# A change to a kernel

A Trainium2 kernel in Tile. Each change is traced through the code before it is run; then its result is given, and at the end why.

## The inputs

From the reference program:

~~~python
kernel_name = 'mk_conv_preact_d4_conv_nhwc96_26d54a'
~~~

The reference program's inputs, by name, type and shape:

~~~text
x: float32 [8, 48, 48, 96]
L0_conv_in_proj_w: float32 [384, 96]
L0_conv_conv_w: float32 [192, 1, 3, 3]
L0_conv_conv_b: float32 [192]
L0_conv_x_proj_weight: float32 [4, 38, 192]
L0_conv_dt_projs_weight: float32 [4, 192, 6]
L0_conv_dt_projs_bias: float32 [4, 192]
L0_conv_A_logs: float32 [768, 16]
L0_conv_Ds: float32 [768]
L0_conv_out_norm_w: float32 [192]
L0_conv_out_norm_b: float32 [192]
L0_conv_out_proj_w: float32 [96, 192]
L1_conv_in_proj_w: float32 [384, 96]
L1_conv_conv_w: float32 [192, 1, 3, 3]
L1_conv_conv_b: float32 [192]
L1_conv_x_proj_w: float32 [4, 48, 192]
L1_conv_dt_proj_w: float32 [4, 192, 16]
L1_conv_dt_proj_b: float32 [4, 192]
L1_conv_A_logs: float32 [768, 16]
L1_conv_Ds: float32 [768]
L1_conv_ln_gamma: float32 [192]
L1_conv_ln_beta: float32 [192]
L1_conv_out_proj_w: float32 [96, 192]
L2_conv_in_proj_w: float32 [384, 96]
L2_conv_conv_w: float32 [192, 1, 3, 3]
L2_conv_conv_b: float32 [192]
L2_conv_x_proj_w: float32 [4, 38, 192]
L2_conv_dt_proj_w: float32 [4, 192, 6]
L2_conv_dt_proj_b: float32 [4, 192]
L2_conv_A_logs: float32 [768, 16]
L2_conv_Ds: float32 [768]
L2_conv_out_norm_g: float32 [192]
L2_conv_out_norm_b: float32 [192]
L2_conv_out_proj_w: float32 [96, 192]
L3_conv_in_proj_w: float32 [96, 384]
L3_conv_conv_w: float32 [192, 1, 3, 3]
L3_conv_conv_b: float32 [192]
L3_conv_x_proj_w: float32 [192, 38]
L3_conv_dt_proj_w: float32 [6, 192]
L3_conv_dt_proj_b: float32 [192]
L3_conv_A_log: float32 [192, 16]
L3_conv_D_skip: float32 [192]
L3_conv_out_proj_w: float32 [192, 96]
L3_conv_ln_g: float32 [192]
L3_conv_ln_b: float32 [192]
~~~

## The kernel

This version passes the check below. Parts that the changes do not touch are left out, as marked.

~~~python
from contextlib import ExitStack
import concourse.bass as bass
import concourse.tile as tile
from concourse import mybir
from concourse._compat import with_exitstack
F32 = mybir.dt.float32
BF16 = mybir.dt.bfloat16
AF = mybir.ActivationFunctionType
ALU = mybir.AluOpType
ENGINES = (
    mybir.EngineType.PE, mybir.EngineType.DVE, mybir.EngineType.Activation,
    mybir.EngineType.Pool, mybir.EngineType.SP,
)
P = 128
NB, H, W, DM = 8, 48, 48, 96
L = H * W
DIN = 192
NS = 16
NLAYER = 4
NPAIR = NB // 2
RANKS = (6, 16, 6, 6)
GROUP = 3
GN_EPS = 1e-5
LN_EPS = 1e-5
DECAY_EPS = 1e-12
LOG_ZERO = -104.0
EDGE = 4 * W
QUAD = 4
PAIRED = NS // 2
ROWS = 10
CHUNKS = [(r * W, min(ROWS, H - r) * W) for r in range(0, H, ROWS)]
NCH = len(CHUNKS)
BANK = 512
SCAN = 16 * W
SCANS = [(s, min(SCAN, L - s)) for s in range(0, L, SCAN)]
EROWS = 3
ECHUNKS = [(r * W, min(EROWS, H - r) * W) for r in range(0, H, EROWS)]
C_CONVW, C_CONVB, C_DTB, C_ALOG, C_D, C_G, C_B = 0, 9, 10, 14, 78, 82, 83
NPAR = 84
def nx(rank):
    return 2 * rank + 4 * NS
def weight_columns(rank):
    o, at = {}, 0
    for name, n in (
        ("inw", 2 * DIN),
        ("xp", 2 * 2 * nx(rank)),
        ("dtw", 4 * DIN),
        ("outw", 2 * DM),
        ("par", 2 * NPAR),
    ):
        o[name] = (at, at + n)
        at += n
    return o, at
@with_exitstack
def ss2d_layers_kernel(ctx: ExitStack, tc: tile.TileContext, x_in, consts, weights, out):
    nc = tc.nc
    cpool = ctx.enter_context(tc.tile_pool(name="const", bufs=1))
    wpool = ctx.enter_context(tc.tile_pool(name="w", bufs=2))
    dpool = ctx.enter_context(tc.tile_pool(name="diag", bufs=1))
    upool = ctx.enter_context(tc.tile_pool(name="u", bufs=4))
    ddpool = ctx.enter_context(tc.tile_pool(name="dd", bufs=2))
    ypool = ctx.enter_context(tc.tile_pool(name="y", bufs=1))
    rpool = ctx.enter_context(tc.tile_pool(name="brow", bufs=2))
    cbpool = ctx.enter_context(tc.tile_pool(name="cb", bufs=9))
    bbpool = ctx.enter_context(tc.tile_pool(name="bb", bufs=3))
    apool = ctx.enter_context(tc.tile_pool(name="da", bufs=4))
    capool = ctx.enter_context(tc.tile_pool(name="carry", bufs=2))
    gnpool = ctx.enter_context(tc.tile_pool(name="gn", bufs=3))
    tmp = ctx.enter_context(tc.tile_pool(name="tmp", bufs=3))
    sm1 = ctx.enter_context(tc.tile_pool(name="sm1", bufs=1))
    sm2 = ctx.enter_context(tc.tile_pool(name="sm2", bufs=2))
    dram = ctx.enter_context(tc.tile_pool(name="dram", bufs=2, space=bass.MemoryType.DRAM))
    pacc = ctx.enter_context(tc.tile_pool(name="pacc", bufs=1, space=bass.MemoryType.PSUM))
    pb = ctx.enter_context(tc.tile_pool(name="pb", bufs=2, space=bass.MemoryType.PSUM))
    psum = ctx.enter_context(tc.tile_pool(name="psum", bufs=2, space=bass.MemoryType.PSUM))
    nc.scalar.preload_act_table_set("natural_log_exp_and_others")
    cst = cpool.tile([P, 2 * P + DM], F32, name="cst")
    nc.sync.dma_start(cst, consts)
    ident = cst[:, 0:P]
    mean_w = cst[:, P : 2 * P]
    group_w = cst[0:DM, 2 * P : 2 * P + DM]
    ones = cpool.tile([P, 1], F32, name="ones")
    nc.gpsimd.memset(ones, 1.0)
    minus = cpool.tile([P, 1], F32, name="minus")
    nc.gpsimd.memset(minus, -1.0)
    ln_eps = cpool.tile([P, 1], F32, name="ln_eps")
    nc.gpsimd.memset(ln_eps, LN_EPS)
    gn_eps = cpool.tile([P, 1], F32, name="gn_eps")
    nc.gpsimd.memset(gn_eps, GN_EPS)
    faded = cpool.tile([P, NPAIR * 12], F32, name="faded")
    decay_eps = cpool.tile([P, 1], F32, name="decay_eps")
    nc.gpsimd.memset(decay_eps, DECAY_EPS)
    PARTS = 3
    NR = PARTS * NS
    pick = cpool.tile([2 * NR, 2, NS], BF16, name="pick")
    sel = cpool.tile([P, 2, NS], F32, name="sel")
# ... lines 97 to 105 left out
    unit = cpool.tile([P, 64], BF16, name="unit")
    nc.gpsimd.memset(unit, 0.0)
    nc.gpsimd.memset(unit[0:1], 1.0)
    unit_row = cpool.tile([P, 1], BF16, name="unit_row")
    nc.gpsimd.memset(unit_row, 1.0)
    twin = cpool.tile([P, 64], F32, name="twin")
    nc.vector.tensor_add(twin, ident[:, 0:64], ident[:, 64:P])
    mine = cpool.tile([P, 2], F32, name="mine")
# ... lines 114 to 116 left out
    off = cpool.tile([P, P], F32, name="off")
    nc.scalar.activation(off, mean_w, AF.Copy, scale=-1.0)
    off_2 = cpool.tile([P, 2, P], F32, name="off_2")
    off_22 = cpool.tile([P, P], F32, name="off_22")
# ... lines 121 to 123 left out
    centre = cpool.tile([P, P], F32, name="centre")
    nc.vector.tensor_add(centre, ident, off)
    centre_22 = cpool.tile([P, P], F32, name="centre_22")
    nc.vector.tensor_add(centre_22, ident, off_22)
    nc.scalar.activation(less, ident, AF.Copy, scale=-1.0)
    minus_group = cpool.tile([DM, DM], F32, name="minus_group")
    nc.scalar.activation(minus_group, group_w, AF.Copy, scale=-1.0)
    class Layer:
        def __init__(self, l):
            self.l = l
            self.rank = r = RANKS[l]
            self.nx = nx(r)
            cols, n = weight_columns(r)
            wt = wpool.tile([P, n], F32, name=f"w_{l}", tag="w")
            nc.sync.dma_start(wt, weights[l])
            part = {k: wt[:, a:b] for k, (a, b) in cols.items()}
            self.inw = part["inw"][0:DM]
            self.xp = part["xp"].rearrange("p (t f m) -> p t f m", t=2, f=2)
            self.dtw = part["dtw"].rearrange("p (k d) -> p k d", k=4)
            self.outw = part["outw"].rearrange("p (t c) -> p t c", t=2)
            self.par = part["par"].rearrange("p (t c) -> p t c", t=2)
            self.diag = None
        def derive(self):
            l = self.l
            self.outw_2 = wpool.tile([P, 2, DM], F32, name=f"outw2_{l}", tag="outw2")
# ... lines 149 to 153 left out
            self.a = wpool.tile([P, 2, 4 * NS], F32, name=f"a_{l}", tag="a")
# ... lines 155 to 157 left out
            self.a2 = wpool.tile([P, 2, 2, 4, PAIRED], F32, name=f"a2_{l}", tag="a2")
            a = self.a.rearrange("p t (k n) -> p t k n", n=NS)
            for g in range(2):
                for h in range(2):
                    for t in range(2):
                        nc.sync.dma_start(
                            self.a2[64 * h : 64 * h + 64, t, g],
                            a[64 * g : 64 * g + 64, t, :, PAIRED * h : PAIRED * h + PAIRED],
                        )
            yield
            self.amax = wpool.tile([P, 2, 4], F32, name=f"amax_{l}", tag="amax")
# ... lines 169 to 172 left out
            self.dsum = wpool.tile([P, 2], F32, name=f"dsum_{l}", tag="dsum")
# ... lines 174 to 177 left out
            self.skip = wpool.tile([P, 2, P], F32, name=f"skip_{l}", tag="skip")
# ... lines 179 to 182 left out
            self.diag = dpool.tile([P, 2, 9, P], F32, name=f"diag_{self.l}", tag="diag")
# ... lines 184 to 191 left out
        def column(self, t, c):
            return self.par[:, int(t == 2), c : c + 1]
# ... lines 194 to 196 left out
    def x_store(l, p):
        if (l, p) not in xs:
            xs[l, p] = dram.tile([2, DM, L], F32, name=f"xs_{l}_{p}", tag=f"xs{p}")
        return xs[l, p]
    def silu(o, i, **kw):
        with tc.issue_after(nc.scalar.activation(o, i, AF.Silu, **kw).ins):
            nc.scalar.preload_act_table_set("natural_log_exp_and_others")
    def bank():
        return psum.tile([P, BANK], F32, name="ps", tag="ps")
    def ends(z):
        return z.rearrange("... (a m) -> ... a m", m=EDGE)[..., 0 : L // EDGE : L // EDGE - 1, :]
    place = {"tiles": 3}
    GATED, READY = "gated", "ready"
    def prologue(l, p, short=False, first=False):
        ly = layers[l]
        gn = gnpool.tile([DM, 2, 2], F32, name=f"gn_{l}_{p}", tag="gn")
        xd = dram.tile([2, 2, ly.nx, L], F32, name=f"xd_{l}_{p}", tag=f"xd{ly.rank}")
        xb = dram.tile([2, 2, PARTS, 2, NS, L], BF16, name=f"xb_{l}_{p}", tag="xb")
        u = [None, None, None]
        state[l, p] = {"gn": gn, "xd": xd, "xb": xb, "u": u}
        src = x_store(l, p)
        def padded(name):
            pad = tmp.tile([P, H + 2, W + 2], F32, name=name, tag="tmp")
            nc.gpsimd.memset(pad[:, 0 : H + 2 : H + 1, :], 0.0)
            nc.gpsimd.memset(pad[:, 1 : H + 1, 0 : W + 2 : W + 1], 0.0)
            return pad
        def convolve(pad, t):
            while place["tiles"] < t and not first:
                yield GATED
            u[t] = upool.tile([P, L], F32, name=f"u_{l}_{p}_{t}", tag="u")
            for c0, m in CHUNKS:
                r0, nr = c0 // W, m // W
                ps = bank()
# ... lines 230 to 250 left out
        for b in range(2):
            x = tmp.tile([DM, L], F32, name=f"x_{l}_{p}_{b}", tag="tmp")
            if l == 0:
                loaded = []
                def load(c0, m):
                    ld = sm2.tile([P, 4, DM], F32, name="ld", tag="ld")
                    nc.sync.dma_start(
                        ld[: m // 4],
                        x_in[2 * p + b, c0 : c0 + m, :].rearrange("(q j) c -> q j c", j=4),
                    )
                    loaded.append(ld)
                load(*CHUNKS[0])
                load(*CHUNKS[1])
                for _ in range(3):
                    yield
                for i, (c0, m) in enumerate(CHUNKS):
                    q, ld = m // 4, loaded[i]
                    ps = bank()
                    for j in range(4):
                        nc.tensor.transpose(
                            ps[0:DM, j * q : (j + 1) * q], ld[:q, j, :], ident[:q, :q]
                        )
                    yield True
                    nc.scalar.copy(
                        x[:, c0 : c0 + m].rearrange("c (q j) -> c j q", j=4),
                        ps[0:DM, :m].rearrange("c (j q) -> c j q", j=4),
                    )
                    if i + 2 < NCH:
                        load(*CHUNKS[i + 2])
                    yield
                nc.sync.dma_start(src[b], x)
            else:
                nc.sync.dma_start(x, src[b])
            for _ in range(4):
                yield
            st = sm1.tile([DM, NCH, 6], F32, name="st", tag="st")
            for i, (c0, m) in enumerate(CHUNKS):
                nc.vector.bn_stats(st[:, i, :], x[:, c0 : c0 + m])
                if i % 2 == 1:
                    yield
            mv = sm1.tile([DM, 2], F32, name="mv", tag="mv")
            nc.vector.bn_aggr(mv, st.rearrange("p a b -> p (a b)"))
            yield
            ps = bank()
            nc.tensor.matmul(ps[0:DM, 0:1], minus_group, mv[:, 0:1], start=True, stop=True)
            yield True
            mg = sm1.tile([DM, 1], F32, name="mg", tag="mg")
            nc.scalar.copy(mg, ps[0:DM, 0:1])
            dv = sm1.tile([DM, 1], F32, name="dv", tag="dv")
            nc.scalar.activation(dv, mv[:, 0:1], AF.Square, bias=mg)
            nc.scalar.activation(dv, dv, AF.Identity, bias=mv[:, 1:2])
            yield
            ps = bank()
            nc.tensor.matmul(ps[0:DM, 0:1], group_w, dv, start=True, stop=True)
            yield True
            scale, shift = gn[:, b, 0:1], gn[:, b, 1:2]
            nc.scalar.activation(scale, ps[0:DM, 0:1], AF.Ln, bias=gn_eps[0:DM])
# ... lines 308 to 312 left out
            q0 = 64 * b
            for c0, m in CHUNKS:
                r0, nr = c0 // W, m // W
                rows = slice(1 + r0, 1 + r0 + nr)
                ps = bank()
                nc.tensor.matmul(
# ... lines 319 to 337 left out
        yield from convolve(pad2, 2)
        def later(i, held, f, *args):
            steps.setdefault(i, []).append((held, f, args))
        def parts_of(o, ph, b, src, dst, rows, m):
            got = {}
            def fetch():
                got["raw"] = raw = sm1.tile([P, L // 4], F32, name="raw", tag="raw")
                for d in range(2):
                    nc.sync.dma_start(raw[rows * d : rows * d + rows, :m], src(d))
            def part_0():
                got["parts"] = parts = sm1.tile([P, PARTS, L // 4], BF16, name="parts", tag="parts")
                nc.scalar.copy(parts[: 2 * rows, 0, :m], got["raw"][: 2 * rows, :m])
            def rest_0():
                raw, at = got["raw"], slice(0, 2 * rows)
                nc.gpsimd.tensor_sub(raw[at, :m], raw[at, :m], got["parts"][at, 0, :m])
            def part_1():
                nc.scalar.copy(got["parts"][: 2 * rows, 1, :m], got["raw"][: 2 * rows, :m])
            def part_2():
                parts, at = got["parts"], slice(0, 2 * rows)
                nc.gpsimd.tensor_sub(parts[at, 2, :m], got["raw"][at, :m], parts[at, 1, :m])
            def store():
                for d in range(2):
                    nc.sync.dma_start(dst(d), got["parts"][rows * d : rows * d + rows, :, :m])
            for i, f in ((0, fetch), (3, part_0), (4, rest_0), (7, part_1), (8, part_2), (11, store)):
                later(o + i, False, f)
        def project(ps, ph, b, half, z, o):
            q = slice(64 * b, 64 * b + 64)
            w = ly.xp[:, 0, ph, :] if half == 0 else ly.xp[q, 1, ph, :]
            z = z(u[b]) if half == 0 else z(u[2])[q]
            nc.tensor.matmul(ps[: ly.nx, o], w, z, start=(half == 0), stop=(half == 1))
        def x_projection(i, ph, b):
            o, got = 15 * i, {}
            def put(ps, c0, m):
                if "xt" not in got:
                    got["xt"] = tmp.tile([ly.nx, L], F32, name=f"xt_{l}_{p}_{ph}_{b}", tag="tmp")
                xt, r0, nr = got["xt"], c0 // W, m // W
                if ph == 0:
                    nc.scalar.copy(xt[:, c0 : c0 + m], ps[: ly.nx, :m])
                else:
                    nc.scalar.copy(
                        xt.rearrange("p (w h) -> p h w", h=H)[:, r0 : r0 + nr, :],
                        ps[: ly.nx, :m].rearrange("p (r w) -> p r w", w=W),
                    )
            def mul(half, c0, m):
                if half == 0:
                    got["ps"] = bank()
                project(got["ps"], ph, b, half, lambda z: z[:, c0 : c0 + m], slice(0, m))
            for j, (c0, m) in enumerate(CHUNKS):
                later(o + 3 * j, True, mul, 0, c0, m)
                later(o + 3 * j + 1, True, mul, 1, c0, m)
                later(o + 3 * j + 2, False, lambda *a: put(got["ps"], *a), c0, m)
            later(o + 15, False, lambda: nc.sync.dma_start(xd[ph, b], got["xt"]))
            row = 2 * ly.rank
            parts_of(
                o + 19, ph, b,
                lambda d: xd[ph, b, row + 2 * NS * d : row + 2 * NS * d + NS, :].rearrange(
                    "n (q m) -> (n q) m", q=4
                ),
                lambda d: xb[ph, b, :, d].rearrange("k n (q m) -> (n q) k m", q=4),
                4 * NS, L // 4,
            )
        def x_projection_of_ends(i, ph, b):
            o, got = 9 * i, {}
            def mul():
                got["ps"] = ps = bank()
                for e in range(2):
                    def end(z):
                        if ph == 0:
                            return z[:, e * (L - EDGE) : e * (L - EDGE) + EDGE]
                        w0 = e * (W - EDGE // H)
                        return z.rearrange("p (h w) -> p w h", w=W)[:, w0 : w0 + EDGE // H, :]
                    for half in range(2):
                        project(ps, ph, b, half, end, slice(e * EDGE, e * EDGE + EDGE))
            def put():
                xt = tmp.tile([ly.nx, 2 * EDGE], F32, name=f"xe_{l}_{p}_{ph}_{b}", tag="tmp")
                nc.scalar.copy(xt, got["ps"][: ly.nx, : 2 * EDGE])
                nc.sync.dma_start(
                    ends(xd[ph, b]), xt.rearrange("n (e m) -> n e m", e=2)
                )
            later(o, True, mul)
            later(o + 1, False, put)
            row = 2 * ly.rank
            def end(d):
                return slice(0, EDGE) if d == 0 else slice(L - EDGE, L)
            parts_of(
                o + 5, ph, b,
                lambda d: xd[ph, b, row + 2 * NS * d : row + 2 * NS * d + NS, end(d)],
                lambda d: xb[ph, b, :, d, :, end(d)].rearrange("k n m -> n k m"),
                NS, EDGE,
            )
        def x_projections(*which):
            for i, (ph, b) in enumerate(which):
                (x_projection_of_ends if short else x_projection)(i, ph, b)
            for i in range(max(steps) + 1):
                held = False
                for holds, f, args in steps.get(i, ()):
                    f(*args)
                    held = held or holds
                yield held
            steps.clear()
# ... lines 438 to 446 left out
    HALF = SCAN // 2
    def load_dt(c):
        r = layers[c.l].rank
        c.dts = sm1.tile([64, SCAN], F32, name="dts", tag="dts")
        for b in c.batches:
            q0 = 32 * b if c.t == 2 else 0
            nc.sync.dma_start(
                c.dts[q0 : q0 + r, : c.m],
                state[c.l, c.p]["xd"][c.ph, b, c.d * r : (c.d + 1) * r, c.c0 : c.c0 + c.m],
            )
    def prepare(c):
        l, p, t, ph, d = c.l, c.p, c.t, c.ph, c.d
        ly, s = layers[l], state[l, p]
        k, r = ph + 2 * d, ly.rank
        dl = ddpool.tile([P, 2, SCAN], F32, name="dl", tag="dl")[:, :, : c.m]
        du = ddpool.tile([P, 2, SCAN], F32, name="du", tag="du")[:, :, : c.m]
# ... lines 463 to 469 left out
        for z in range(0, c.m, HALF):
            m = min(HALF, c.m - z)
            at = slice(z, z + m)
            ps = bank()
            v = ps[:, :m]
            for b in c.batches:
                q0 = 32 * b if t == 2 else 0
                o = ps[64 * b : 64 * b + 64] if t == 2 else ps
                chans = slice(P, DIN) if t == 2 else slice(0, P)
                nc.tensor.matmul(
                    o[:, :m], ly.dtw[q0 : q0 + r, k, chans], dts[q0 : q0 + r, at],
                    start=True, stop=True,
                )
            yield
            e, w1, lg, x = du[:, 0, at], du[:, 1, at], dl[:, 0, at], dl[:, 1, at]
            bias = ly.column(t, C_DTB + k)
            nc.scalar.activation(e, v, AF.Abs, bias=bias)
# ... lines 487 to 493 left out
            for g in range(2):
                nc.tensor.matmul(
                    v[64 * g : 64 * g + 64], unit, unit_row.to_broadcast([P, m]),
                    start=True, stop=False,
                )
            for w, z1 in ((less, w1), (ident, e), (ident, lg), (ident, x)):
                for g in range(2):
                    half = slice(64 * g, 64 * g + 64)
                    nc.tensor.matmul(v[half], w[:, half], z1, start=False, stop=(z1 is x))
                if z1 is e or z1 is x:
                    yield
            def times_u(o):
                if ph == 0:
                    nc.vector.tensor_mul(o, v, u[:, c.c0 + z : c.c0 + z + m])
                    return
                r0 = (c.c0 + z) // H
                nc.vector.tensor_mul(
                    o.rearrange("p (w h) -> p w h", h=H),
                    v.rearrange("p (w h) -> p w h", h=H),
                    u[:, r0 : r0 + m // H, :],
                )
# ... lines 515 to 521 left out
            for g in range(2):
                for h in range(2):
                    nc.scalar.copy(dl[64 * h : 64 * h + 64, g, at], v[64 * g : 64 * g + 64])
            if z + m == c.m:
                if l == NLAYER - 1:
                    c.sum_up()
                c.ready = True
            yield
            times_u(du[:, 0, at])
            yield
            for h in (1, 0):
                nc.scalar.copy(du[64 * h : 64 * h + 64, 1, at], du[64:P, 0, at])
            nc.scalar.copy(du[64:P, 0, at], du[0:64, 0, at])
            if z + m < c.m:
                yield
    def pieces(m):
        return [(z, min(BANK, m - z)) for z in range(0, m, BANK)]
    def spread_rows(o, rows, batches, states):
        for h, (b, n) in enumerate(zip(batches, states)):
            nc.tensor.matmul(
                o[64 * h : 64 * h + 64], pick[:, b, n : n + 1].to_broadcast([2 * NR, 64]), rows,
                start=True, stop=True,
            )
    late_act, late_sums = [], []
    def collected():
        some = bool(late_sums)
        while late_sums:
            late_sums.pop(0)()
        return some
    def catch_up():
        while late_act:
            nc.scalar.copy(*late_act.pop(0))
    class Chunk:
        def __init__(self, l, p, t, ph, d, i, group, turned):
            self.l, self.p, self.t, self.ph, self.d, self.group = l, p, t, ph, d, group
            self.c0, self.m = SCANS[i if d == 0 else len(SCANS) - 1 - i]
            self.first, self.last = i == 0, i == len(SCANS) - 1
            self.turned, self.turns = turned, self.last and d == 0
            self.batches = range(2) if t == 2 else (t,)
            self.brow = self.acc = self.dts = None
            self.ready = False
            self.cb, self.da, self.rq, self.b = {}, {}, {}, {}
        def sum_up(self):
            for g, f in enumerate(self.dl):
                f = f if self.d == 0 else f[:, ::-1]
                nc.vector.tensor_tensor_scan(
                    f, ones.to_broadcast([P, self.m]), f,
                    0.0 if self.first else self.group["sum", g], ALU.mult, ALU.add,
                )
                self.group["sum", g] = z = capool.tile([P, 1], F32, name="sum", tag=f"sum{g}")
                nc.scalar.copy(z, f[:, self.m - 1 : self.m])
        def pooled(self, n):
            return n in (2, 4, 7, 9, 12, 15) and self.l < NLAYER - 1
        def states(self, n):
            return n // 2, n // 2 + PAIRED
        def fetch(self, o, first, n):
            xd = state[self.l, self.p]["xd"]
            b = n % 2 if self.t == 2 else self.t
            for h, i in enumerate(self.states(n)):
                row = 2 * layers[self.l].rank + 2 * NS * self.d + first + i
                nc.sync.dma_start(
                    o[64 * h : 64 * h + 64, : self.m],
                    xd[self.ph, b, row : row + 1, self.c0 : self.c0 + self.m].to_broadcast(
                        [64, self.m]
                    ),
                )
        def load_b(self, n):
            if not self.pooled(n):
                return
            self.b[n] = b = bbpool.tile([P, SCAN], F32, name="bb", tag="bb")
            self.fetch(b, 0, n)
        def weigh(self, n):
            if self.pooled(n):
                b = self.b[n][:, : self.m]
                nc.gpsimd.tensor_mul(b, b, self.du[n % 2])
        def load_rows(self):
            if self.brow is not None:
                return
            self.brow = rpool.tile([2 * NR, SCAN], BF16, name="brow", tag="brow")
            for j, b in enumerate(range(2) if self.t == 2 else (self.t, self.t)):
                nc.sync.dma_start(
                    self.brow[NR * j : NR * j + NR, : self.m],
                    state[self.l, self.p]["xb"][
                        self.ph, b, :, self.d, :, self.c0 : self.c0 + self.m
                    ],
                )
        def load(self, n):
            if n == 0:
                self.load_rows()
            self.cb[n] = cb = cbpool.tile([P, SCAN], F32, name="cb", tag="cb")
            self.fetch(cb, NS, n)
        def decay(self, n):
            if not self.pooled(n):
                self.exp(n, apool.tile([P, SCAN], F32, name="da", tag="da"))
        def exp(self, n, da):
            self.da[n] = da = da[:, : self.m]
            k, i = self.ph + 2 * self.d, n // 2
            nc.scalar.activation(
                da, self.dl[n % 2], AF.Exp,
                scale=layers[self.l].a2[:, int(self.t == 2), n % 2, k, i : i + 1],
            )
        def spread(self, n):
            if self.l == NLAYER - 1:
                self.rq[n] = rq = bbpool.tile([P, SCAN], F32, name="rq", tag="bb")[:, : self.m]
                nc.scalar.activation(rq, self.da[n], AF.Ln, bias=decay_eps)
                nc.scalar.activation(rq, rq, AF.Exp, scale=-1.0)
            if self.pooled(n):
                self.exp(n, pb.tile([P, 2 * BANK], F32, name="b", tag="b"))
                return
            self.b[n] = b = pb.tile([P, 2 * BANK], F32, name="b", tag="b")
# ... lines 632 to 636 left out
        def scan(self, n):
            m = self.m
            way = (lambda z: z) if self.d == 0 else (lambda z: z[:, ::-1])
            carries = self.group["carry"]
            start = 0.0 if self.first else carries[:, n : n + 1]
            da, c = self.da.pop(n), self.cb[n][:, :m]
            b = self.b.pop(n)[:, :m]
            if not self.pooled(n):
                nc.vector.tensor_mul(b, self.du[n % 2], b)
# ... lines 646 to 648 left out
            else:
                h = self.rq.pop(n)
                nc.vector.tensor_mul(b, h, b)
                nc.vector.tensor_tensor_scan(
# ... lines 653 to 656 left out
            if not self.last:
                end = m - 1 if self.d == 0 else 0
                late_act.append((carries[:, n : n + 1], h[:, end : end + 1]))
        def halves(self, z):
            return z.rearrange("p (a m) -> p a m", a=2)
        def y_part(self, y):
            if self.ph == 0:
                return self.halves(y[:, self.c0 : self.c0 + self.m])
            w0, nw = self.c0 // H, self.m // H
            return y.rearrange("p (h w) -> p w h", w=W)[:, w0 : w0 + nw, :].rearrange(
                "p (a w) h -> p a w h", a=2
            )
        def begin_sum(self):
# ... lines 670 to 673 left out
            self.acc = pacc.tile([P, 2, BANK], F32, name="acc", tag="acc")
# ... lines 675 to 678 left out
            for a in range(2):
                for g in range(2):
                    at = slice(64 * g, 64 * g + 64)
                    nc.tensor.matmul(
                        self.acc[at, a, : self.m // 2], w[:, at], self.y_part(z)[:, a],
                        start=True, stop=False,
                    )
        def add_up(self, n):
# ... lines 687 to 690 left out
            pair = n - 1 - (n - 1) % 2
            a = n - 1 - pair
            for g in range(2):
                c = self.halves(self.cb[pair + g][:, : self.m])
                nc.tensor.matmul(
                    self.acc[64 * g : 64 * g + 64, a, : self.m // 2], twin, c[:, a, :],
                    start=False, stop=(pair + 2 == NS and not self.turns),
                )
                if a == 1:
                    del self.cb[pair + g]
            if n == NS and not self.turns:
                late_sums.append(self.collect)
        def collect(self):
            l, p, t, s = self.l, self.p, self.t, state[self.l, self.p]
            if self.ph == self.d == 0 and self.first:
                s["y", t] = ypool.tile([P, L], F32, name=f"y_{l}_{p}_{t}", tag="y")
            acc = self.acc[:, :, : self.m // 2]
            if self.ph == 1:
                acc = acc.rearrange("p a (w h) -> p a w h", h=H)
            nc.scalar.copy(self.y_part(s["y", t]), acc)
            if self.ph == self.d == 1 and self.last:
                if t == 0:
                    s["yd"] = dram.tile([3, P, L], F32, name=f"yd_{l}_{p}", tag="yd")
                nc.sync.dma_start(s["yd"][t], s["y", t])
    class Edge:
        def __init__(self, l, p, t, ph, d):
            self.l, self.p, self.t, self.ph, self.d = l, p, t, ph, d
            self.c0, self.m = 0 if d == 0 else L - EDGE, EDGE
            self.at = slice(self.c0, self.c0 + EDGE)
            self.first, self.last = ph == d == 0, ph == d == 1
            self.batches = range(2) if t == 2 else (t,)
            self.brow = self.acc = self.dts = None
            self.ready = False
            self.cb, self.da, self.rq, self.b = {}, {}, {}, {}
        def sum_up(self):
            f = self.dl[0] if self.d == 0 else self.dl[0][:, ::-1]
            nc.vector.tensor_tensor_scan(
                f, ones.to_broadcast([P, EDGE]), f, 0.0, ALU.mult, ALU.add
            )
            i, k = 12 * self.p + groups.index((self.t, self.ph, self.d)), self.ph + 2 * self.d
            nc.vector.tensor_scalar(
                faded[:, i : i + 1], f[:, EDGE - 1 : EDGE],
                layers[self.l].amax[:, int(self.t == 2), k : k + 1],
                LOG_ZERO, ALU.mult, ALU.is_le,
            )
        @staticmethod
        def quad(z, pitch=EDGE):
            return z[:, : QUAD * pitch].rearrange("p (n m) -> p n m", n=QUAD)[:, :, :EDGE]
        def load_b(self, i):
            pass
        weigh = load_b
        def load(self, i):
            s = state[self.l, self.p]
            if i == 0:
                self.brow = rpool.tile([2 * NR, SCAN], BF16, name="brow", tag="brow")
                for j, b in enumerate(range(2) if self.t == 2 else (self.t, self.t)):
                    nc.sync.dma_start(
                        self.brow[NR * j : NR * j + NR, :EDGE],
                        s["xb"][self.ph, b, :, self.d, :, self.at],
                    )
            row = 2 * layers[self.l].rank + 2 * NS * self.d + NS + QUAD * i
            cb = cbpool.tile([P, SCAN], F32, name="cb", tag="cb")
            self.cb[i] = cb = self.quad(cb)
            for b in self.batches:
                o = cb[64 * b : 64 * b + 64] if self.t == 2 else cb
                rows = s["xd"][self.ph, b, row : row + QUAD, self.at]
                nc.sync.dma_start(
                    o, rows.unsqueeze(0).to_broadcast([64 if self.t == 2 else P, QUAD, EDGE])
                )
        def decay(self, i):
            self.da[i] = da = self.quad(apool.tile([P, SCAN], F32, name="da", tag="da"))
            for j in range(QUAD):
                n = (self.ph + 2 * self.d) * NS + QUAD * i + j
                nc.scalar.activation(
                    da[:, j, :], self.dl[0], AF.Exp,
                    scale=layers[self.l].a[:, int(self.t == 2), n : n + 1],
                )
        def spread(self, i):
            self.rq[i] = rq = self.quad(bbpool.tile([P, SCAN], F32, name="rq", tag="bb"))
            nc.scalar.activation(rq, self.da[i], AF.Ln, bias=decay_eps)
            nc.scalar.activation(rq, rq, AF.Exp, scale=-1.0)
            b = pb.tile([P, 2 * BANK], F32, name="b", tag="b")
            self.b[i] = b = self.quad(b, 2 * BANK // QUAD)
            for j in range(QUAD):
                spread_rows(
                    b[:, j, :], self.brow[:, :EDGE],
                    range(2) if self.t == 2 else (0, 0), [QUAD * i + j] * 2,
                )
        def scan(self, i):
            way = (lambda z: z) if self.d == 0 else (lambda z: z[:, ::-1])
            b, h, c = self.b.pop(i), self.rq.pop(i), self.cb[i]
            nc.vector.tensor_mul(b, self.du[0].unsqueeze(1).to_broadcast([P, QUAD, EDGE]), b)
            nc.vector.tensor_mul(b, h, b)
            for j in range(QUAD):
                nc.vector.tensor_tensor_scan(
                    way(h[:, j, :]), ones.to_broadcast([P, EDGE]), way(b[:, j, :]), 0.0,
                    ALU.mult, ALU.add,
                )
            nc.gpsimd.tensor_mul(c, c, self.da.pop(i))
            nc.gpsimd.tensor_mul(c, c, h)
        def add_up(self, i):
            if i == 0:
                self.acc = pacc.tile([P, 2 * BANK], F32, name="acc", tag="acc")
            c = self.cb.pop(i)
            for j in range(QUAD):
                nc.tensor.matmul(
                    self.acc[:, :EDGE], ident, c[:, j, :],
                    start=(i == j == 0), stop=(QUAD * i + j == NS - 1),
                )
            if QUAD * i + QUAD == NS:
                late_sums.append(self.collect)
        def collect(self):
            l, p, t, s = self.l, self.p, self.t, state[self.l, self.p]
            if self.first:
                s["y", t] = ypool.tile([P, L], F32, name=f"y_{l}_{p}_{t}", tag="y")
# ... lines 806 to 810 left out
            if self.ph == 0:
                v = y[:, self.at]
            else:
                w0 = self.at.start // H
                v = y.rearrange("p (h w) -> p w h", w=W)[:, w0 : w0 + EDGE // H, :]
                acc = acc.rearrange("p (w h) -> p w h", h=H)
            nc.vector.tensor_add(v, v, acc)
            if self.last:
                if t == 0:
                    s["yd"] = dram.tile([3, P, L], F32, name=f"yd_{l}_{p}", tag="yd")
                nc.sync.dma_start(s["yd"][t], y)
    def epilogue(l, p):
        ly, s = layers[l], state[l, p]
        gn, yd, src = s["gn"], s["yd"], x_store(l, p)
        dst = x_store(l + 1, p) if l + 1 < NLAYER else None
        EM = EROWS * W
        def half(b):
            return slice(64 * b, 64 * b + 64)
        def over_channels(ps, z, own, own_2, tiles):
            for t in tiles:
                if t < 2:
                    nc.tensor.matmul(ps[:, t, :], own, z[:, t, :], start=True, stop=False)
                    nc.tensor.matmul(ps[:, t, :], off_2[:, t, :], z[:, 2, :], start=False, stop=True)
                    continue
                for b in range(2):
                    o = ps[half(b), 2, :]
                    nc.tensor.matmul(o, off[:, 0:64], z[:, b, :], start=True, stop=False)
                    nc.tensor.matmul(o, own_2[:, half(b)], z[:, 2, :], start=False, stop=True)
        def three():
            return bank()[:, : 3 * EM].rearrange("p (t m) -> p t m", t=3)
        loaded = {}
        def load(i):
            at = slice(ECHUNKS[i][0], sum(ECHUNKS[i]))
            x = sm2.tile([DM, 2, EM], F32, name="ex", tag="ex")
            nc.sync.dma_start(x, src[:, :, at].rearrange("b c m -> c b m"))
            y = sm2.tile([P, 3, EM], F32, name="ey", tag="ey")
            nc.sync.dma_start(y, yd[:, :, at].rearrange("t p m -> p t m"))
            loaded[i] = x, y
        load(0)
        for _ in range(3):
            yield
        for i, (c0, m) in enumerate(ECHUNKS):
            at = slice(c0, c0 + m)
            x, y = loaded.pop(i)
            ps = three()
            over_channels(ps, y, centre, centre_22, (0, 1))
            yield True
            over_channels(ps, y, centre, centre_22, (2,))
            xn = sm1.tile([DM, 2, EM], F32, name="exn", tag="exn")
# ... lines 860 to 865 left out
            yc = sm1.tile([P, 3, EM], F32, name="eyc", tag="eyc")
# ... lines 867 to 878 left out
            yield
            for t, ts in ((0, slice(0, 2)), (2, slice(2, 3))):
                nc.scalar.activation(
                    yc[:, ts, :], yc[:, ts, :], AF.Identity,
# ... lines 883 to 889 left out
            for b in range(2):
# ... lines 891 to 893 left out
                )
            if i + 1 < len(ECHUNKS):
                load(i + 1)
            yield True
# ... lines 898 to 901 left out
            if dst is not None:
                ps = bank()[0:DM, : 2 * EM].rearrange("p (b m) -> p b m", b=2)
                for b in range(2):
                    nc.tensor.matmul(
                        ps[:, b, :], ident[0:DM, 0:DM], x[:, b, :], start=True, stop=False
                    )
                    nc.tensor.matmul(
                        ps[:, b, :], ly.outw[:, 0, :], yc[:, b, :], start=False, stop=False
                    )
                    nc.tensor.matmul(
                        ps[:, b, :], ly.outw_2[:, b, :], yc[:, 2, :], start=False, stop=True
                    )
                yield True
                nc.scalar.copy(x, ps)
                yield
                nc.sync.dma_start(dst[:, :, at].rearrange("b c m -> c b m"), x)
                continue
            q = m // 2
            ps = bank()[:q, : 4 * DM].rearrange("q (h b c) -> q h b c", h=2, b=2)
            for h in range(2):
                z = slice(h * q, h * q + q)
                for b in range(2):
                    o = ps[:, h, b, :]
                    nc.tensor.matmul(o, x[:, b, z], ident[0:DM, 0:DM], start=True, stop=False)
                    nc.tensor.matmul(o, yc[:, b, z], ly.outw[:, 0, :], start=False, stop=False)
                    nc.tensor.matmul(o, yc[:, 2, z], ly.outw_2[:, b, :], start=False, stop=True)
            yield True
            st = sm2.tile([P, 4, DM], F32, name="eo", tag="ld")
            st = st[:q].rearrange("q (h b) c -> q h b c", h=2)
            nc.scalar.copy(st, ps)
            for b in range(2):
                nc.sync.dma_start(
                    out[2 * p + b, at, :].rearrange("(h q) c -> q h c", h=2), st[:, :, b, :]
                )
            yield
        del state[l, p]
    def drain(g):
        for _ in g:
            pass
    def step(g):
        next(g, None)
    class Side:
        def __init__(self, g=(), total=1):
            self.g, self.total, self.made, self.held = iter(g), total, 0, False
    def side_step(*sides):
        for s in sorted(sides, key=lambda s: (not s.held, s.made / s.total)):
            got = next(s.g, s)
            s.held = got is True
            if got is not s and got is not GATED:
                s.made += 1
                return True
        return False
    marks = []
    def mark():
        marks.append(len(tc._region_blocks()[0].instructions))
    def keep_order(a, b):
        last = {}
        info = mybir.DependencyInfo(mybir.DependencyClass.NoSync, mybir.DependencyReason.DATA)
        for i in tc._region_blocks()[0].instructions[a:b]:
            if i.engine in ENGINES:
                if i.engine in last:
                    tc.add_manual_dep(i, last[i.engine], info, reason="order")
                last[i.engine] = i.name
    groups = [(t, ph, d) for t in range(3) for ph in range(2) for d in range(2)]
    LAG = 2
    LOADS, DECAYS = 3, 2
    def run(pairs, short):
        def units():
            for l, p in pairs:
                for gi, (t, ph, d) in enumerate(groups):
                    if l in short:
                        c = Edge(l, p, t, ph, d)
# ... lines 974 to 976 left out
                    group = {}
                    for i in range(len(SCANS)):
                        c = Chunk(l, p, t, ph, d, i, group, c if d == 1 and i == 0 else None)
                        for n in range(NS):
                            yield (l, p, (gi * len(SCANS) + i) * NS + n), c, n
        def begin(l, p, first=False):
            if l not in layers:
                layers[l] = Layer(l)
            return prologue(l, p, l in short, first)
        todo = list(units())
        def rest_of_sum(k):
            before = todo[k - 1][1] if k > 0 else None
            if isinstance(before, Chunk) and (k == len(todo) or todo[k][1] is not before):
                before.add_up(NS)
        def get_ready(k):
            def early(ahead, what):
                for i in range(0 if k == 0 else k + ahead, min(k + ahead + 1, len(todo))):
                    getattr(todo[i][1], what)(todo[i][2])
            early(LOADS + 1, "load_b")
# ... lines 996 to 998 left out
            if k < len(todo):
                (l, p, _), c, n = todo[k]
                if n == 0 and c.first and l not in short:
                    c.group["carry"] = capool.tile([P, NS], F32, name="carry", tag="carry")
                c.spread(n)
            early(DECAYS, "weigh")
            for i in range(k + DECAYS if k else 1, min(k + DECAYS + 1, len(todo))):
                todo[i][1].decay(todo[i][2])
        rest = begin(*pairs[0], first=True)
        while next(rest) is not READY:
            pass
        rest = Side(rest)
        chunks = list(dict.fromkeys(c for _, c, _ in todo))
        drain(prepare(chunks[0]))
        behind = ahead = Side()
        coming = iter(())
        done = None
        mark()
        get_ready(0)
        for k, ((l, p, unit), c, n) in enumerate(todo):
            at = pairs.index((l, p))
            following = pairs[at + 1] if at + 1 < len(pairs) else None
            if l in short and unit == 0:
                mark()
            per = NS // QUAD if l in short else NS
            all_units = len(groups) * (per if l in short else len(SCANS) * per)
            place["tiles"] = 3 * unit // all_units
            if done:
                behind, done = Side(epilogue(*done), 195), None
            if unit == LAG and following:
                ahead = Side(begin(*following), 300)
            if k == 0:
                coming_to = 1
                coming = prepare(chunks[coming_to])
            if n == max(0, per - 1 - DECAYS):
                while coming_to < len(chunks) and not chunks[coming_to].ready:
                    next(coming)
            if n == 6 and coming_to < len(chunks):
                z = chunks[coming_to]
                if (z.l, z.p) == (l, p):
                    z.load_rows()
            if n == 10 and coming_to + 1 < len(chunks):
                z = chunks[coming_to + 1]
                if (z.l, z.p) == (l, p):
                    load_dt(z)
            busy = collected()
            get_ready(k + 1)
            catch_up()
            c.scan(n)
            if n == per - 1:
                drain(coming)
# ... lines 1050 to 1052 left out
                coming_to = chunks.index(c) + 2
                coming = prepare(chunks[coming_to]) if coming_to < len(chunks) else iter(())
            def beside():
                step(coming)
                for _ in range(10 if l in short else 0 if ends else 1):
                    side_step(rest) or side_step(behind, ahead)
            ends = l not in short and k > LAG and todo[k - LAG][2] == 0
            if busy and l not in short:
                beside()
            if k >= LAG:
                (bl, bp, _), b, bn = todo[k - LAG]
                rest_of_sum(k - LAG)
                if bl in short:
                    collected()
                b.add_up(bn)
                if k > LAG and todo[k - LAG - 1][0][:2] != (bl, bp):
                    done = todo[k - LAG - 1][0][:2]
            if not (busy and l not in short):
                beside()
        for i in range(len(todo) - LAG, len(todo)):
            collected()
            rest_of_sum(i)
            todo[i][1].add_up(todo[i][2])
            catch_up()
        collected()
        rest_of_sum(len(todo))
        collected()
        drain(epilogue(*pairs[-1]))
    last = NLAYER - 1
    run([(l, p) for l in range(NLAYER) for p in range(NPAIR)], (last,))
    keep_order(*marks[:2])
    every = sm1.tile([P, 1], F32, name="every", tag="every")
    nc.vector.tensor_reduce(every, faded, mybir.AxisListType.X, ALU.min)
    ps = bank()
    nc.tensor.matmul(ps[0:1, 0:1], every, ones, start=True, stop=True)
    again = sm1.tile([1, 1], mybir.dt.int32, name="again", tag="again")
    nc.vector.tensor_scalar(again, ps[0:1, 0:1], P - 0.5, None, ALU.is_lt)
    with tc.If(nc.values_load(again, min_val=0, max_val=1) > 0):
        run([(last, p) for p in range(NPAIR)], ())
_KEYS = {
    0: ("L0_conv_", "in_proj_w", "conv_w", "conv_b", "x_proj_weight", "dt_projs_weight",
        "dt_projs_bias", "A_logs", "Ds", "out_norm_w", "out_norm_b", "out_proj_w"),
    1: ("L1_conv_", "in_proj_w", "conv_w", "conv_b", "x_proj_w", "dt_proj_w", "dt_proj_b",
        "A_logs", "Ds", "ln_gamma", "ln_beta", "out_proj_w"),
    2: ("L2_conv_", "in_proj_w", "conv_w", "conv_b", "x_proj_w", "dt_proj_w", "dt_proj_b",
        "A_logs", "Ds", "out_norm_g", "out_norm_b", "out_proj_w"),
    3: ("L3_conv_", "in_proj_w", "conv_w", "conv_b", "x_proj_w", "dt_proj_w", "dt_proj_b",
        "A_log", "D_skip", "ln_g", "ln_b", "out_proj_w"),
}
def _pack(l, inputs):
    import numpy as np
# ... lines 1104 to 1115 left out
    def both(a):
        return np.stack([a[:P], np.concatenate([a[P:], a[P:]])], axis=1)
    phases = [
        np.concatenate([xp[ph, :r], xp[ph + 2, :r], xp[ph, r:], xp[ph + 2, r:]]).T
        for ph in range(2)
# ... lines 1121 to 1134 left out
    w = np.zeros((P, n), np.float32)
    w[:DM, slice(*cols["inw"])] = inw.T
    w[:, slice(*cols["xp"])] = both(np.stack(phases, axis=1)).reshape(P, -1)
    flat = dtw.transpose(2, 0, 1).reshape(r, 4 * DIN)
    w[:r, slice(*cols["dtw"])] = flat
    w[32 : 32 + r, slice(*cols["dtw"])] = flat
    w[:, slice(*cols["outw"])] = both(outw.T).reshape(P, -1)
    w[:, slice(*cols["par"])] = both(par).reshape(P, -1)
    return w
def kernel(**inputs):
# ... lines 1145 to 1155 left out
    for l in range(NLAYER):
        arrays[f"w{l}_dram"] = _pack(l, inputs)
    nc = bacc.Bacc("TRN2", target_bir_lowering=False, num_devices=1)
    args = {
        n: nc.dram_tensor(n, a.shape, mybir.dt.from_np(a.dtype), kind="ExternalInput").ap()
        for n, a in arrays.items()
    }
    out = nc.dram_tensor("out_dram", (NB, L, DM), F32, kind="ExternalOutput").ap()
# ... lines 1164 to 1171 left out
~~~

## The check

Each version is built for the chip and then run in the instruction-level simulator with its race detector on. The run must end, and the outputs must be finite and agree with the reference within bounds. A version can fail by a data race, a semaphore race, a deadlock, NaN or inf, wrong values, a read of memory that it has not written, or a refusal by the build. The simulator fills memory that was never written with NaN and refuses most reads of bytes that still belong to an earlier tile. Tile gives a tile its slot at its first write; tiles of one tag take their slots in the order in which the code first writes them, while other ready work may be reordered; a deadlock over slots is found when the kernel is built. The race detector takes semaphore waits and drains, with what follows from them, as order. Queue order serves between TensorE's matmuls and transposes, except in the row-tile case below; on another engine it does not order a compute instruction's write after an earlier compute instruction's read, whatever the distance. It also counts as data races, when nothing orders them, two engines on one PSUM bank and 32-partition quadrant, reads included; two matmuls from different row tiles of one tiling mode into one bank and quadrant; and two Pool instructions in which different Q7 cores both read or both write the same 16 partitions, the cores being counted from each operand's start partition. A wait on an engine's compute instruction covers its earlier compute instructions. Most reads of SBUF or PSUM bytes last written under another tensor's name are refused, padding included.

## Change 1, to the kernel above

~~~diff
--- before.py
+++ after.py
@@ -278,10 +278,14 @@
                     if i + 2 < NCH:
                         load(*CHUNKS[i + 2])
                     yield
-                nc.sync.dma_start(src[b], x)
-            else:
-                nc.sync.dma_start(x, src[b])
-            for _ in range(4):
+            for c0, m in CHUNKS:
+                piece = slice(c0, c0 + m)
+                if l == 0:
+                    nc.sync.dma_start(src[b, :, piece], x[:, piece])
+                else:
+                    nc.sync.dma_start(x[:, piece], src[b, :, piece])
+                yield
+            for _ in range(2):
                 yield
             st = sm1.tile([DM, NCH, 6], F32, name="st", tag="st")
             for i, (c0, m) in enumerate(CHUNKS):
@@ -386,7 +390,10 @@
                 later(o + 3 * j, True, mul, 0, c0, m)
                 later(o + 3 * j + 1, True, mul, 1, c0, m)
                 later(o + 3 * j + 2, False, lambda *a: put(got["ps"], *a), c0, m)
-            later(o + 15, False, lambda: nc.sync.dma_start(xd[ph, b], got["xt"]))
+            def store(c0, m):
+                nc.sync.dma_start(xd[ph, b, :, c0 : c0 + m], got["xt"][:, c0 : c0 + m])
+            for j, (c0, m) in enumerate(CHUNKS):
+                later(o + 3 * j + 3 if ph == 0 else o + 14 + j // 2, False, store, c0, m)
             row = 2 * ly.rank
             parts_of(
                 o + 19, ph, b,
@@ -542,7 +549,11 @@
                 o[64 * h : 64 * h + 64], pick[:, b, n : n + 1].to_broadcast([2 * NR, 64]), rows,
                 start=True, stop=True,
             )
-    late_act, late_sums = [], []
+    late_act, late_sums, late_stores = [], [], []
+    def store_some(n):
+        for _ in range(min(n, len(late_stores))):
+            o, z, at = late_stores.pop(0)
+            nc.sync.dma_start(o[:, at], z[:, at])
     def collected():
         some = bool(late_sums)
         while late_sums:
@@ -711,7 +722,8 @@
             if self.ph == self.d == 1 and self.last:
                 if t == 0:
                     s["yd"] = dram.tile([3, P, L], F32, name=f"yd_{l}_{p}", tag="yd")
-                nc.sync.dma_start(s["yd"][t], s["y", t])
+                for z in range(0, L, SCAN // 2):
+                    late_stores.append((s["yd"][t], s["y", t], slice(z, z + SCAN // 2)))
     class Edge:
         def __init__(self, l, p, t, ph, d):
             self.l, self.p, self.t, self.ph, self.d = l, p, t, ph, d
@@ -1023,6 +1035,7 @@
             per = NS // QUAD if l in short else NS
             all_units = len(groups) * (per if l in short else len(SCANS) * per)
             place["tiles"] = 3 * unit // all_units
+            store_some(NS if done else 1)
             if done:
                 behind, done = Side(epilogue(*done), 195), None
             if unit == LAG and following:
@@ -1077,6 +1090,7 @@
         collected()
         rest_of_sum(len(todo))
         collected()
+        store_some(NS)
         drain(epilogue(*pairs[-1]))
     last = NLAYER - 1
     run([(l, p) for l in range(NLAYER) for p in range(NPAIR)], (last,))
~~~

### Trace

1. Hunks in order.
 - Prologue: the single `x`/`src[b]` DMA becomes five column pieces, each with a yield; the four trailing yields become two. It touches `x` (tag `tmp`) and DRAM tag `xs{p}`.
 - `x_projection`: one store of `xt` into `xd[ph, b]` becomes five, at new step numbers.
 - A new list `late_stores` and `store_some(n)`, which pops entries and issues DMAs on the sync queue.
 - `Chunk.collect`: the store of `s["y", t]` into `s["yd"][t]` becomes six queued entries of 384 columns.
 - `run`: `store_some(NS if done else 1)` near the top of each unit.
 - The end of `run`: `store_some(NS)` before the last epilogue.

2. Prologue pieces. CHUNKS start at 0, 480, 960, 1440, 1920, with lengths 480 four times and 384 once, so the union is exactly 0..2304. For l = 0, `x` has been written by five `nc.scalar.copy` calls over the same ranges before the first store. For l > 0 each piece is loaded before the `bn_stats` loop that reads it, since that loop comes after all five yields. Both sides are the same shape, [96, m], and are F32. Tile derives the waits from the accesses, so the split loses none.

3. `xt` pieces. Does any store precede its `put`? For ph 0, `put` j sits at o+3j+2 and the store at o+3j+3: 2 then 3, 8 then 9, 14 then 15. For ph 1, `put` scatters every chunk over the columns through `"p (w h) -> p h w"`, so all five must come first. The last is at o+14, and stores j = 0 and 1 are also at o+14. `steps[i]` is a list run in append order, and the `later` calls of the `put` loop run before those of the store loop, so `put` 4 comes first. The other stores fall at o+15, o+15 and o+16. The first reader is `fetch` at o+19. `store` takes c0 and m as arguments, so no late binding changes them. This hunk closes.

4. The `y` slot. `ypool` has bufs=1, so could the six late stores of tile t come after the first write of tile t+1? `collect` for the last chunk of t appends six entries, and each later unit issues one. The next `y` tile is written by the next chunk's `collect`, sixteen units later (`NS` units per chunk). Six units suffice. The release therefore hangs on DMAs written earlier in the code, and no slot cycle arises.

5. Who writes `yd[2]` before the epilogue reads it? The boundary between two Chunk pairs, for example (0,0) to (0,1), is followed by unit number. A pair has 12 groups x 3 chunks x 16 = 576 units.
 - Unit 2 of the new pair: k - LAG is the new pair's unit 0. `rest_of_sum(k - LAG)` calls `before.add_up(NS)`, whose printed end is `late_sums.append(self.collect)`. `if bl in short: collected()` does not fire, as layer 0 is not short. The condition on `todo[k - LAG - 1]` compares the old pair with the new one and sets `done`.
 - Unit 3: `store_some(NS if done else 1)` runs with `done` set. But the old pair's last `collect` is still in `late_sums`, and the entries for t = 1 went out long ago, so the list is empty and nothing is stored. `behind` then becomes the epilogue's `Side`. Only afterwards does `busy = collected()` run that `collect`, which appends the six `yd[2]` entries.
 - Unit 4: `store_some(1)` issues columns 0..384; the last piece goes at unit 9.
 In the version before, `collect` itself issued the DMA at unit 3, ahead of any side step.

6. Can the epilogue's first step come at unit 3? `busy` is true and l is not short, so `beside()` runs right after `c.scan(n)`. `ends` tests `todo[k - LAG][2] == 0`; here that is n = 1, so the loop runs once: `side_step(rest) or side_step(behind, ahead)`. At unit 2 `ends` was true and no side step was taken, so `ahead` has made 0. Both `behind` and `ahead` have the key (True, 0.0), the sort is stable, and `behind` goes first, unless `rest` still has a step to give.

7. Is `rest` finished? Lines 1050 to 1052 and the prologue's last lines are left out. The printed totals bear on it: `Side(epilogue(*done), 195)` and `Side(begin(*following), 300)`, 495 steps together. The pair offers one side step in each of 576 units, less about 36 where `ends` holds: about 540. The gates in `convolve` (`and not first`) do not hold `rest`, which was begun with `first=True`; even in a later prologue the last gate, t = 2, opens at `place["tiles"]` = 2, which is unit 384. Such a later prologue has about 180 side steps there for the last convolution and the projections; four projections in one list take 15 x 3 + 31 = 76 steps. So the prologue generator behind `rest`, which no gate holds, steps after READY included, should be used up before the boundary. An exhausted `rest` returns itself as `got`, `side_step(rest)` gives False, and `behind` steps. This remains an estimate, because some yields are unseen.

8. What that first step does: `load(0)` issues `nc.sync.dma_start(y, yd[:, :, at].rearrange("t p m -> p t m"))` with `at` = 0..144 and all three t. `yd[2, :, 0:144]` has no writer yet; its store is written in the code only at unit 4. Tile orders accesses as the code gives them, so the later store waits on this read rather than the reverse. No race arises. For (0,0) the DRAM tile is in its first use, so those bytes were never written. Adding waits cannot mend it, since the producer comes later in program order.

9. Remaining boundaries. Into the short layer, `bl in short` makes `collected()` run at unit 2, before `done` is acted on, so the flush at the next unit sends all six pieces. Edge pairs store `y` directly. At the end of `run`, `collected()` precedes `store_some(NS)`, which precedes the epilogue. Only Chunk-to-Chunk boundaries suffer; the first is (0,0) to (0,1).

10. Weighing. The split stores and the `y` slot hold up. The flush meant to precede the epilogue runs one `collected()` too early and stores nothing. Were `rest` still active from unit 3 on, the six units would hide the mistake; the step counts speak against that. The expected first failure is the epilogue's `load(0)` reading unwritten bytes of `yd[2]`; NaN further on would be its consequence.

Verdict before the run: it reads memory that it has not written, or goes out of bounds (chance of passing: 27 in 100).

### Result

The version produced NaN or inf.

~~~text
NonfiniteError: yd_0_0_4621 has 18432 nan elements, 33.33333333333333%
~~~

## Trying a fix

Step 5 found it. The message's 18432 NaNs are 128 x 144: step 8's `yd[2, :, 0:144]` of `yd_0_0`, one third of the three-tile read. The flush must follow `busy = collected()` yet precede `beside()`, and must remember `done`, which is cleared in between.

~~~diff
--- before.py
+++ after.py
@@ -1036,5 +1036,5 @@
             all_units = len(groups) * (per if l in short else len(SCANS) * per)
             place["tiles"] = 3 * unit // all_units
-            store_some(NS if done else 1)
+            ended = done
             if done:
                 behind, done = Side(epilogue(*done), 195), None
@@ -1056,4 +1056,5 @@
                     load_dt(z)
             busy = collected()
+            store_some(NS if ended else 1)
             get_ready(k + 1)
             catch_up()
~~~

At unit 3 `collected()` now appends the six entries and `store_some(NS)` empties the list before any side step reaches `load(0)`. Ordinary tiles still finish in six units, well before the next `y` write. Into the short layer, unit 2 collects and unit 3 flushes, before an Edge writes `y` at unit 5. The remaining risk is a later fault in the split prologue or `xt` stores that the early stop hid; it looks small. Chance of passing: 86 in 100.

The patched version passed the check.

The pass confirms the fault; a chip was not tried, nor any hunk alone. The patch cures it: only the order of flush and append changed, and `yd[2]` leaves in one burst at a pair boundary, as intended. "The flush must follow `busy = collected()`" is too strict: flushing inside `collect` would serve. "before an Edge writes `y` at unit 5" is off: unit 5 queues that `collect`, unit 6 runs it.

## Why change 1 failed

The deciding rule is Tile's: it orders accesses as the code writes them, so a read written before its producer cannot wait for it. Before the change, `collect` issued the DMA itself, ahead of the epilogue's first step. A chip would be harmed too: the epilogue would take whatever HBM held there (not run).

The trace in hindsight. Steps 5, 6 and 8 decided it and hold. Step 10 named the right read, but its "NaN further on would be its consequence" put the NaN too late: the message names the DRAM tile itself. The verdict's class, a read of unwritten memory, was therefore not the one reported.

Step 7 was an estimate resting on left-out lines (part of the prologue). The failing run supports it: `load(0)` did run before the late stores of `yd[2]`. The other counts hold: six pieces, 576 units, and 76 steps for a list of four projections, though the lines that call `x_projections` are left out. The trace named no second fault, and the patched version showed none.

To carry over. When a direct store becomes a queued one, find where entries are appended and where the flush runs in the same loop trip, and check at each boundary that the flush comes after the last append and before the first reader.
